# A change to a kernel

A Trainium2 kernel in raw Bass for eight cores. Each change is traced through the code before it is run; then its result is given, and at the end why.

## The inputs

The reference program's inputs, by name, type and shape, before any split over the cores:

~~~text
x: float32 [4, 512, 512]
ctx_1024: float32 [4, 512, 256]
L0_xattn_in_proj_w: float32 [512, 256]
L0_xattn_conv_w: float32 [512, 4]
L0_xattn_conv_b: float32 [512]
L0_xattn_x_proj_w: float32 [48, 512]
L0_xattn_dt_proj_w: float32 [512, 16]
L0_xattn_dt_proj_b: float32 [512]
L0_xattn_A_log: float32 [512, 16]
L0_xattn_D: float32 [512]
L0_ffn_lut: float32 [16]
L0_ffn_gate_idx: int32 [1376, 512]
L0_ffn_up_idx: int32 [1376, 512]
L0_ffn_down_idx: int32 [512, 1376]
~~~

## The kernel

This version passes the check below. Parts that the changes do not touch are left out, as marked.

~~~python
from contextlib import ExitStack
import concourse.bass as bass
import concourse.mybir as mybir
ALU = mybir.AluOpType
ACT = mybir.ActivationFunctionType
AX = mybir.AxisListType
F32 = mybir.dt.float32
F16 = mybir.dt.float16
I32 = mybir.dt.int32
I16 = mybir.dt.int16
P = 128
EPS = 1e-5
INTER = 1376
CORES = 8
def mamba_ffn(nc, ctx_t, x_gate, x_own, win_t, conv_w, conv_b, xproj_t, dt_t, dt_b, a_log, d_skip, lut_rep, shape_c,
              idx_gu, idx_dn, out):
    DM, L = ctx_t.shape
    DI = win_t.shape[1]
    DS = a_log.shape[1]
    DR = dt_t.shape[0]
    KC = conv_w.shape[1]
    NX = xproj_t.shape[1]
    TO, HID = x_own.shape
    ET, KM, TT, ST = DI // P, DM // P, TO // P, HID // P
    OWN = L - TO
    NLUT = 16
    NPAIR = NLUT // 2
    HALF = P // 2
    KG = HID // HALF
    JT = -(-INTER // P)
    NH = 2 * JT
    JD = 5
    NS = NH + JD
    TREE = JT - JD
    GRP = 2
    NGRP = DS // GRP
    DEC_RING = 3
    FAR, EVEN = 2, 6
    HSLOTS = 4
    YSLOTS = 3
    RING = 4
    ACT_LINES = (5, 3, 1, 6, 2, 4, 0)
    LINES = len(ACT_LINES)
    PLANES = NLUT // 2
    def rows(j):
        return min(P, INTER - j * P)
    def width(s):
        return KG * rows(s // 2) if s < NH else 2 * HID
    def gu_col(s):
        return sum(width(t) for t in range(s))
    def units(s):
        return [(c, min(512, width(s) - c)) for c in range(0, width(s), 512)]
    def unit_no(s):
        return sum(len(units(t)) for t in range(s))
    b_d = nc.dram_tensor("b_scratch", [DS, L], F32, kind="Internal").ap()
    ctx = ExitStack()
    with ctx:
        def sem(name):
            return ctx.enter_context(nc.semaphore(name))
        def sb(name, shape, dt=F32, stack=ctx):
            return stack.enter_context(nc.sbuf_tensor(name, shape, dt))
        bank = [ctx.enter_context(nc.psum_tensor(f"bank{i}", [P, 512], F32)) for i in range(8)]
        w_gu = sb("w_gu", [P, 2 * KG * INTER], F16)
        idx_d = sb("idx_d", [P, TREE, HID], I16)
        delta = sb("delta", [P, ET, L])
        du = sb("du", [P, ET, L])
        x1 = sb("x1", [P, TT, HID])
        gz = sb("gz", [P, TT, DI])
        acc_d = sb("acc_d", [P, TT, DI])
        z_t = sb("z_t", [P, TT, DI])
        ct = sb("ct", [P, TT, DS])
        neg_a = sb("neg_a", [P, ET, DS])
        cw = sb("cw", [P, ET, KC])
        vec = sb("vec", [P, 3, ET])
        halves = sb("halves", [P, 2 * ET])
        cb_half, d_half = halves[:, 0:ET], halves[:, ET:2 * ET]
        consts = sb("consts", [P, 2 * P + 2])
        ident, stripe = consts[:, 0:P], consts[:, P:2 * P]
        below, keep = consts[:, 2 * P:2 * P + 1], consts[:, 2 * P + 1:2 * P + 2]
        lut_in = sb("lut_in", [P, NLUT // 2 + NLUT])
        lut_s = sb("lut_s", [P, NLUT // 2 + NLUT])
        lut_half, lut_all = lut_s[:, 0:NLUT // 2], lut_s[:, NLUT // 2:]
        lut_d = sb("lut_d", [P, NPAIR])
        lut_hi16 = sb("lut_hi16", [P, NPAIR], F16)
        lut_parts = sb("lut_parts", [P, PLANES, 2])
        table = sb("table", [P, PLANES, P], F16)
        lut_i = sb("lut_i", [P, 2], I32)
        sc = sb("sc", [P, 8])
        out_scale, tanh_scale = sc[:, 0:1], sc[:, 1:2]
        half = sb("half", [P, ST])
        stats = sb("stats", [P, ST, 6])
        mv = sb("mv", [P, ST, 2])
        zsc = sb("zsc", [P, 4, ST])
        stats2 = sb("stats2", [P, TT, 6])
        mv2 = sb("mv2", [P, TT, 2])
        nsc = sb("nsc", [P, 3, TT])
        zn = x1[:].rearrange("p a (b t) -> p (a b) t", t=TO)
        z_tanh = z_t[:].rearrange("p a (b t) -> p (a b) t", t=TO)
        with ExitStack() as before:
            xpad = sb("xpad", [P, ET, L + KC - 1], stack=before)
            conv_diag = sb("conv_diag", [P, 2, KC, P], stack=before)
            warm = sb("warm", [P, 512], F16, stack=before)
            d_diag = sb("d_diag", [P, ET, P], stack=before)
            u_sb = sb("u_sb", [P, ET, L], stack=before)
            v_half = sb("v_half", [P, ET, L], stack=before)
            v_tanh = sb("v_tanh", [P, ET, L], stack=before)
            xg_sb = sb("xg_sb", [P, ST, HID], stack=before)
            xproj_sb = sb("xproj_sb", [P, ET, NX], stack=before)
            dt_sb = sb("dt_sb", [DR, DI], stack=before)
            xdbl = sb("xdbl", [NX, L], stack=before)
            sb("pad", [P, 564], stack=before)
            ctx_sb = sb("ctx_sb", [P, KM, L], stack=before)
            win_sb = sb("win_sb", [P, KM, DI], stack=before)
        with ExitStack() as scanning:
            sb("under_wd", [P, JD * HID], stack=scanning)
            y_part = sb("y_part", [P, YSLOTS, TT, DI], stack=scanning)
            assert TREE * HID == YSLOTS * TT * DI
            h = sb("h", [P, HSLOTS, ET, L], stack=scanning)
            b_rows = sb("b_rows", [P, 2, GRP, L], stack=scanning)
        wd = sb("wd", [P, JT, 2, HID], F16)
        wd_hi, wd_lo = wd[:, :, 0, :], wd[:, :, 1, :]
        pair = sb("pair", [P, 2, NPAIR, HID])
        bit0 = sb("bit0", [P, 2, HID], I16)
        bits = sb("bits", [P, 3, HID], I16)
        sb("rest", [P, HSLOTS * ET * L + 2 * GRP * L - 2 * NPAIR * HID - 5 * HID // 2])
        with ExitStack() as decoding:
            plane = sb("plane", [P, PLANES, 2 * KG * P], F16, stack=decoding)
            idx_in = sb("idx_in", [P, 2, KG * P], I32, stack=decoding)
            idx_s = sb("idx_s", [P, 2, 2 * KG * P], I16, stack=decoding)
        xn = sb("xn", [P, TT, KG, 2, HALF])
        xt_hi = sb("xt_hi", [P, KG, TO], F16)
        xt_lo = sb("xt_lo", [P, KG, TO], F16)
        g_tanh = sb("g_tanh", [P, RING, TO])
        q_gate = sb("q_gate", [P, RING, TO])
        h_hi = sb("h_hi", [P, JT, TO], F16)
        sb("under_planes", [P, PLANES * KG * P - TT * HID * 2 - KG * TO - 2 * RING * TO - JT * TO // 2])
        out_sb = sb("out_sb", [P, TT, HID])
        h_lo = sb("h_lo", [P, JT, TO], F16)
        names = """warm_ready cw_loaded cb_loaded vec_loaded consts_loaded lut_loaded xg_loaded proj_loaded
            x_loaded
            idxd_loaded half_ready halves_ready proj_half pad_zero setup_act diag_ready skip_diag lut_step table_ready xp_ready xpad_ready v_ready
            vh_ready u_ready xdbl_ready xdbl_copied dt_ready abs_ready relu_ready exp_ready w_ready t_ready ln_ready
            lnt_ready delta_ready du_ready ctt_ready ct_ready ud_ready ud_copied zstat zpow zn_ready ztanh_ready
            gz_ready gzt_ready gz_copied b_stored idx_cast planes_ready plane_free unit_ready unit_copied db_done dec_done scan_done
            ht_ready yp_ready y_even y_odd merged accd_done x1_ready fin_stat npow xn_ready xnt_ready xhi_ready
            xlo_ready
            bit0_ready masks_ready pairs_act line_seven picked level wdhi_ready wdlo_ready gu_ready tanh_ready q_ready
            hs_ready hhi_ready hlo_ready dn_ready out_ready out_stored""".split()
        S = {name: sem(name) for name in names}
        idx_loaded = [sem(f"idx_loaded{i}") for i in range(2)]
        in_loaded = [sem(f"in_loaded{k}") for k in range(KM)]
        conv_step = [sem(f"conv_step{i}") for i in range(2)]
        b_loaded = [sem(f"b_loaded{i}") for i in range(2)]
        block = ctx.enter_context(nc.Block())
        DEC_BANK = (0, 1, 2)
        CONV_BANK = (7, 3, 4, 5)
        CONV_PE = 2
        XP_ORDER = (2, 0, 3, 1)
        U_ORDER = (2, 3, 0, 1)
        V_COUNT = {2: 1, 3: 2, 0: 4, 1: 6}
        WARM = 11
        WARM_TURN = 8
        WARM_SCAN = 16
        WARM_BLOCK = 3
        GU_BANK = (7, 0, 1, 2)
        OUT_PART = ((3, 0, 0, HID), (4, 1, 0, HID // 2), (5, 1, HID // 2, HID))
        TURN_BANK = (3, 4)
        DECAY_BANK = (5, 6, 7)
        IN_SCAN = 2
        TILES = (2,) * 10 + (1,) * 5 + (0,)
        SCAN_STEPS = [IN_SCAN + sum(TILES[:n]) for n in range(DS + 1)]
        assert SCAN_STEPS[DS] == NS and all(TILES[:DS - 1])
        def group(s):
            return sum(s >= SCAN_STEPS[n] for n in range(DS))
        def offset(s):
            g = group(s)
            return sum(width(t) for t in range(SCAN_STEPS[g - 1] if g else 0, s))
        def planes_through(g):
            return PLANES * (IN_SCAN + g)
        GATES = ((0,), (1, 2), (3, 4), (5,), (6, 7), (8, 9), (10,))
        assert len(GATES) == TREE + 1 and [j for g in GATES for j in g] == list(range(JT))
        def idx_count(s):
            return sum(16 if t < NH else 32 for t in range(s % 2, s + 1, 2))
        def decay_bank(n, et):
            return bank[DECAY_BANK[(n * ET + et) % DEC_RING]]
        @block.sync
        def _(sp):
            def load_idx(s):
                if s >= 2:
                    sp.wait_ge(S["idx_cast"], s - 1)
                if s < NH:
                    w = width(s)
                    sp.dma_start(idx_in[:, s % 2, 0:w], idx_gu[:, gu_col(s):gu_col(s) + w])\
                        .then_inc(idx_loaded[s % 2], 16)
                else:
                    j = s - NH
                    for side in range(2):
                        sp.dma_start(idx_in[side * HALF:(side + 1) * HALF, s % 2, :].rearrange("p (a h) -> p a h", a=2),
                                     idx_dn[:, j * HID:(j + 1) * HID].rearrange("(a p) h -> p a h", a=2))\
                            .then_inc(idx_loaded[s % 2], 16)
            for k in range(KM):
                sp.dma_start(ctx_sb[:, k, :], ctx_t[k * P:(k + 1) * P, :]).then_inc(in_loaded[k], 16)
                sp.dma_start(win_sb[:, k, :], win_t[k * P:(k + 1) * P, :]).then_inc(in_loaded[k], 16)
            sp.dma_start(xproj_sb[:], xproj_t.rearrange("(t p) k -> p t k", p=P)).then_inc(S["proj_loaded"], 16)
# ... lines 205 to 214 left out
            for g in range(NGRP):
                if g >= 2:
                    for s in range(SCAN_STEPS[(g - 2) * GRP], SCAN_STEPS[(g - 1) * GRP]):
                        if s + 2 < NS:
                            load_idx(s + 2)
                    sp.wait_ge(S["db_done"], (g - 1) * GRP)
                sp.dma_start(b_rows[:, g % 2], b_d[g * GRP:(g + 1) * GRP, :].partition_broadcast(P))\
                    .then_inc(b_loaded[g % 2], 16)
                if g == 1:
                    load_idx(3)
# ... lines 225 to 235 left out
        @block.gpsimd
        def _(pool):
            pool.memset(half[:], -0.5).then_inc(S["half_ready"], 1)
            for et in range(ET):
                pool.memset(xpad[:, et, 0:KC - 1], 0.0).then_inc(S["pad_zero"], 1)
            pool.wait_ge(S["cb_loaded"], 16)
            pool.tensor_scalar(cb_half, vec[:, 0, :], 0.5, 1.0, ALU.mult, ALU.mult).then_inc(S["halves_ready"], 1)
            pool.wait_ge(S["proj_loaded"], 32)
            pool.tensor_scalar(xproj_sb[:], xproj_sb[:], 0.5, 1.0, ALU.mult, ALU.mult).then_inc(S["proj_half"], 1)
            pool.wait_ge(S["vec_loaded"], 48)
            pool.tensor_scalar(d_half, vec[:, 2, :], 0.5, 1.0, ALU.mult, ALU.mult).then_inc(S["halves_ready"], 1)
            pool.wait_ge(S["consts_loaded"], 16)
            pool.wait_ge(S["halves_ready"], 2)
            for et in range(ET):
                pool.tensor_scalar(d_diag[:, et, :], ident, d_half[:, et:et + 1], 1.0, ALU.mult, ALU.mult)\
                    .then_inc(S["skip_diag"], 1)
            pool.wait_ge(S["zstat"], ST + 3)
            pool.wait_ge(S["half_ready"], 1)
            pool.tensor_tensor(zsc[:, 2, :], zsc[:, 0, :], half[:], ALU.pow).then_inc(S["zpow"], 1)
            pool.wait_ge(S["zpow"], 1)
            pool.tensor_scalar(zsc[:, 3, :], zsc[:, 2, :], 0.5, 1.0, ALU.mult, ALU.mult).then_inc(S["zpow"], 1)
            pool.wait_ge(S["zpow"], 2)
            for st in range(ST):
                pool.tensor_scalar(zn[:, st, :], xg_sb[:, st, 0:TO], zsc[:, 1, st:st + 1], zsc[:, 3, st:st + 1],
                                   ALU.add, ALU.mult).then_inc(S["zn_ready"], 1)
            pool.dma_start(idx_d[:], idx_dn[:, JD * HID:].rearrange("p (j h) -> p j h", j=TREE)).then_inc(S["idxd_loaded"], 16)
            def state(n):
                g = n // GRP
                if n == 1:
                    pool.wait_ge(S["db_done"], 1)
                else:
                    pool.wait_ge(S["planes_ready"], planes_through(n - 1))
                if n % GRP == 0:
                    pool.wait_ge(b_loaded[g % 2], 16 * (g // 2 + 1))
                if n >= HSLOTS:
                    pool.wait_ge(S["ht_ready"], (n - HSLOTS + 1) * TT)
                pool.tensor_tensor(h[:, n % HSLOTS], du[:],
                                   b_rows[:, g % 2, n % GRP:n % GRP + 1, :].to_broadcast([P, ET, L]),
                                   ALU.mult).then_inc(S["db_done"], 1)
            def add(n):
                pool.wait_ge(S["yp_ready"], (n + 1) * TT)
                if n == 0:
                    pool.wait_ge(S["ud_copied"], TT)
                if n % 2 == 0:
                    if n >= 2:
                        pool.wait_ge(S["y_even"], 16 * (n // 2))
                    pool.dma_start(acc_d[:], y_part[:, n % YSLOTS], accum_op=ALU.add).then_inc(S["y_even"], 16)
                else:
                    if n >= 5:
                        pool.wait_ge(S["y_odd"], 16 * ((n - 3) // 2))
                    pool.dma_start(z_t[:], y_part[:, n % YSLOTS], accum_op=ALU.add).then_inc(S["y_odd"], 16)
            def merge():
                pool.wait_ge(S["yp_ready"], (DS - 1) * TT)
                pool.wait_ge(S["planes_ready"], planes_through(DS - 1))
                pool.wait_ge(S["y_even"], 16 * (DS // 2 - 1))
                pool.tensor_tensor(acc_d[:], acc_d[:], y_part[:, (DS - 2) % YSLOTS], ALU.add).then_inc(S["merged"], 1)
                pool.wait_ge(S["merged"], 1)
                pool.wait_ge(S["y_odd"], 16 * (DS // 2 - 2))
                for tt in range(TT):
                    pool.tensor_tensor(acc_d[:, tt], acc_d[:, tt], z_t[:, tt], ALU.add).then_inc(S["merged"], 1)
            pool.wait_ge(S["zn_ready"], ST)
            for n in range(1, DS):
                state(n)
                if n >= 2 and n != 3:
                    add(n - 2)
            merge()
            for tt in range(TT):
                pool.wait_ge(S["fin_stat"], 6 * tt + 6)
                pool.tensor_tensor(nsc[:, 2, tt:tt + 1], nsc[:, 0, tt:tt + 1], half[:, tt:tt + 1], ALU.pow)\
                    .then_inc(S["npow"], 1)
            def low_down(j):
                pool.wait_ge(S["wdhi_ready"], j + 1)
                pool.tensor_tensor(wd_lo[:, JD + j, :], pair[:, j % 2, 0, :], wd_hi[:, JD + j, :], ALU.subtract)\
                    .then_inc(S["wdlo_ready"], 1)
            for j in range(TREE):
                low_down(j)
        @block.scalar
        def _(act):
            act.dma_start(cw[:], conv_w.rearrange("(t p) k -> p t k", p=P)).then_inc(S["cw_loaded"], 16)
            act.dma_start(consts[:], shape_c).then_inc(S["consts_loaded"], 16)
            act.dma_start(lut_in[:], lut_rep).then_inc(S["lut_loaded"], 16)
            act.preload_act_table_set("exp_and_others")
            with nc.allow_non_contiguous_dma(reason="512 numbers each"):
                act.dma_start(vec[:, 0, :], conv_b.rearrange("(t p) -> p t", p=P)).then_inc(S["cb_loaded"], 16)
                act.wait_ge(in_loaded[KM - 1], 32)
                act.dma_start(vec[:, 1, :], dt_b.rearrange("(t p) -> p t", p=P)).then_inc(S["vec_loaded"], 16)
                act.dma_start(vec[:, 2, :], d_skip.rearrange("(t p) -> p t", p=P)).then_inc(S["vec_loaded"], 16)
            act.dma_start(neg_a[:], a_log.rearrange("(t p) n -> p t n", p=P)).then_inc(S["vec_loaded"], 16)
            def copy_unit(s, i):
                c, w = units(s)[i]
                k = unit_no(s) + i
                act.wait_ge(S["unit_ready"], k + 1)
                if s < NH:
                    act.copy(w_gu[:, gu_col(s) + c:gu_col(s) + c + w], bank[DEC_BANK[k % 3]][:, 0:w])\
                        .then_inc(S["unit_copied"], 1)
                else:
                    r = slice(i * HALF, (i + 1) * HALF)
                    act.copy(wd_hi[r, s - NH, :], bank[DEC_BANK[k % 3]][0:HALF, :])
                    act.copy(wd_lo[r, s - NH, :], bank[DEC_BANK[k % 3]][HALF:P, :]).then_inc(S["unit_copied"], 1)
            def copy_units(s):
                for i in range(len(units(s))):
                    copy_unit(s, i)
            def cast(s):
                act.wait_ge(idx_loaded[s % 2], idx_count(s))
                w, g, c = width(s), group(s), offset(s)
                if g >= 2:
                    act.wait_ge(S["planes_ready"], planes_through(g - 2))
                act.activation(idx_s[:, g % 2, c:c + w], idx_in[:, s % 2, 0:w], ACT.Identity, bias=below)\
                    .then_inc(S["idx_cast"], 1)
            def decay(r):
                n, et = r // ET, r % ET
                if r >= DEC_RING:
                    act.wait_ge(S["scan_done"], r - DEC_RING + 1)
                if n == 0:
                    act.wait_ge(S["delta_ready"], et + 1)
                act.activation(decay_bank(n, et)[:], delta[:, et, :], ACT.Exp,
                               scale=neg_a[:, et, n:n + 1]).then_inc(S["dec_done"], 1)
            def weigh(n):
                m = n - YSLOTS
                if n == 0:
                    act.wait_ge(S["ct_ready"], 1)
                if n == 1:
                    act.wait_ge(S["gz_ready"], 1)
                    part = z_t
                else:
                    part = y_part[:, n % YSLOTS]
                if m >= 0 and m % 2 == 0:
                    act.wait_ge(S["y_even"], 16 * (m // 2 + 1))
                if m >= 3 and m % 2 == 1:
                    act.wait_ge(S["y_odd"], 16 * ((m - 1) // 2))
                for tt in range(TT):
# ... lines 367 to 391 left out
            for et in range(ET):
# ... lines 393 to 396 left out
                act.activation(delta[:, et, :], bank[CONV_BANK[et]][:], ACT.Relu, bias=vec[:, 1, et:et + 1])\
                    .then_inc(S["relu_ready"], 1)
                act.wait_ge(S["abs_ready"], et + 1)
                act.activation(v_half[:, et, :], v_half[:, et, :], ACT.Exp, scale=-1.0).then_inc(S["exp_ready"], 1)
                act.wait_ge(S["exp_ready"], et + 1)
                act.activation(v_tanh[:, et, :], v_half[:, et, :], ACT.Identity, bias=1.0).then_inc(S["w_ready"], 1)
                act.activation(du[:, et, :], v_half[:, et, :], ACT.Ln, bias=1.0).then_inc(S["ln_ready"], 1)
            act.activation(neg_a[:], neg_a[:], ACT.Exp).then_inc(S["setup_act"], 1)
            act.wait_ge(S["setup_act"], 1)
            act.mul(neg_a[:], neg_a[:], -1.0).then_inc(S["setup_act"], 1)
            act.wait_ge(S["ctt_ready"], 1)
            act.copy(ct[:], bank[6][:, 0:TT * NX].rearrange("p (t k) -> p t k", k=NX)[:, :, DR + DS:NX])\
                .then_inc(S["ct_ready"], 1)
            act.wait_ge(S["ct_ready"], 1)
            for r in range(DEC_RING):
                decay(r)
            copy_units(0)
            cast(2)
            act.preload_act_table_set("exp_and_others")
            act.wait_ge(S["zn_ready"], ST)
            act.activation(z_tanh, zn, ACT.Tanh).then_inc(S["ztanh_ready"], 1)
            for n in range(DS):
                for r in range(n * ET + DEC_RING, (n + 1) * ET):
                    decay(r)
                if n and TILES[n] == 1:
                    cast(SCAN_STEPS[n])
                if n:
                    own = range(SCAN_STEPS[n - 1], SCAN_STEPS[n])
                    for s in own:
                        for k in range(len(units(s))):
                            if (s, k) != (own[0], 0):
                                copy_unit(s, k)
                            if (s, k) == (own[0], 1) and TILES[n] == 2:
                                cast(SCAN_STEPS[n] + 1)
                if n == 0:
                    for tt in range(TT):
                        act.wait_ge(S["ud_ready"], tt + 1)
                        act.copy(acc_d[:, tt, :], bank[TURN_BANK[tt]][:]).then_inc(S["ud_copied"], 1)
                    copy_units(1)
                    cast(3)
# ... lines 437 to 447 left out
            def line(j, k):
                if j >= 2 and k == 6:
                    act.wait_ge(S["picked"], 2 * (j - 1))
                if j >= 2 and k == 4:
                    act.wait_ge(S["level"], j - 1)
                if j >= 2 and k == 0:
                    act.wait_ge(S["wdlo_ready"], j - 1)
                act.activation(pair[:, j % 2, k, :], bit0[:, j % 2, :], ACT.Identity, scale=lut_d[:, k:k + 1],
                               bias=lut_all[:, 2 * k:2 * k + 1]).then_inc(S["pairs_act"], 1)
            def high_down(j):
                act.wait_ge(S["level"], j + 1)
                if j == 0:
                    act.wait_ge(S["scan_done"], DS * ET)
                    act.wait_ge(S["merged"], 1 + TT)
                act.copy(wd_hi[:, JD + j, :], pair[:, j % 2, 0, :]).then_inc(S["wdhi_ready"], 1)
            def gate(j):
                r = rows(j)
                act.wait_ge(S["gu_ready"], j + 1)
                if j >= RING:
                    act.wait_ge(S["q_ready"], j - RING + 1)
                act.activation(g_tanh[0:r, j % RING, :], bank[GU_BANK[j % 4]][0:r, 0:TO], ACT.Tanh,
                               scale=tanh_scale[0:r, :]).then_inc(S["tanh_ready"], 1)
            def high_h(j):
                r = rows(j)
                act.wait_ge(S["hs_ready"], j + 1)
                act.copy(h_hi[0:r, j, :], q_gate[0:r, j % RING, :]).then_inc(S["hhi_ready"], 1)
# ... lines 474 to 504 left out
        def _(dve):
# ... lines 506 to 545 left out
            def planes(g, first, last, qs=range(PLANES)):
                w = sum(width(s) for s in range(first, last))
                c = offset(first)
                dve.wait_ge(S["idx_cast"], last)
                for q in qs:
                    if g and q + 1 < PLANES:
                        dve.wait_ge(S["plane_free"], (PLANES - 1) * (g - 1) + q + 1)
                    elif g:
                        dve.wait_ge(S["unit_ready"], unit_no(SCAN_STEPS[g - 1]))
                    dve.tensor_scalar(plane[:, q, c:c + w], idx_s[:, g % 2, c:c + w], float(q), None,
                                      ALU.is_equal).then_inc(S["planes_ready"], 1)
            def take(i):
                et = U_ORDER[i]
                dve.wait_ge(S["vh_ready"], V_COUNT[et])
                dve.scalar_tensor_tensor(u_sb[:, et, :], v_tanh[:, et, :], 1.0, delta[:, et, :],
                                         ALU.add, ALU.mult).then_inc(S["u_ready"], 1)
            dve.wait_ge(S["pad_zero"], ET)
            dve.wait_ge(S["cb_loaded"], 16)
            for et in range(CONV_PE, ET):
                dve.wait_ge(S["xpad_ready"], XP_ORDER.index(et) + 1)
                dve.tensor_scalar(delta[:, et, :], xpad[:, et, 0:L], cw[:, et, 0:1], vec[:, 0, et:et + 1],
                                  ALU.mult, ALU.add).then_inc(conv_step[et - CONV_PE], 1)
                for k in range(1, KC):
                    dve.wait_ge(conv_step[et - CONV_PE], k)
                    dve.scalar_tensor_tensor(delta[:, et, :], xpad[:, et, k:k + L], cw[:, et, k:k + 1],
                                             delta[:, et, :], ALU.mult, ALU.add).then_inc(conv_step[et - CONV_PE], 1)
            take(0)
            take(1)
            planes(0, 0, 1, range(1))
            take(2)
            planes(0, 0, 1, range(1, 5))
            take(3)
            planes(0, 0, 1, range(5, PLANES))
            dve.wait_ge(S["xg_loaded"], 16)
            for st in range(ST):
                dve.bn_stats(stats[:, st, :], xg_sb[:, st, :]).then_inc(S["zstat"], 1)
            dve.wait_ge(S["zstat"], ST)
            for st in range(ST):
                m = dve.bn_aggr(mv[:, st, :], stats[:, st, :])
            m.then_inc(S["zstat"], 1)
            dve.wait_ge(S["zstat"], ST + 1)
            dve.tensor_scalar(zsc[:, 0, :], mv[:, :, 1], EPS, None, ALU.add).then_inc(S["zstat"], 1)
            dve.tensor_scalar(zsc[:, 1, :], mv[:, :, 0], -1.0, None, ALU.mult).then_inc(S["zstat"], 1)
            planes(0, 1, 2, range(5))
            def rounding(et):
                dve.wait_ge(S["w_ready"], et + 1)
                dve.scalar_tensor_tensor(v_tanh[:, et, :], v_tanh[:, et, :], 1.0, v_half[:, et, :],
                                         ALU.subtract, ALU.subtract).then_inc(S["t_ready"], 1)
            def less_rounding(et):
                dve.wait_ge(S["t_ready"], et + 1)
                dve.wait_ge(S["relu_ready"], et + 1)
                dve.tensor_tensor(delta[:, et, :], delta[:, et, :], v_tanh[:, et, :], ALU.subtract)\
                    .then_inc(S["lnt_ready"], 1)
            def plus_log(et):
                dve.wait_ge(S["ln_ready"], et + 1)
                dve.wait_ge(S["lnt_ready"], et + 1)
                dve.tensor_tensor(delta[:, et, :], delta[:, et, :], du[:, et, :], ALU.add)\
                    .then_inc(S["delta_ready"], 1)
            def delta_u(et):
                dve.wait_ge(S["delta_ready"], et + 1)
                dve.scalar_tensor_tensor(du[:, et, :], delta[:, et, :], 0.5, u_sb[:, et, :],
                                         ALU.mult, ALU.mult).then_inc(S["du_ready"], 1)
            FILL = ((5,), (6,), (7,), ())
            for et in range(ET):
                rounding(et)
                planes(0, 1, 2, FILL[et][:1])
                if et == ET - 1:
                    delta_u(et - 1)
                less_rounding(et)
                planes(0, 1, 2, FILL[et][1:])
                if 0 < et < ET - 1:
                    delta_u(et - 1)
                plus_log(et)
            delta_u(ET - 1)
            dve.wait_ge(S["du_ready"], ET)
            dve.wait_ge(S["ud_ready"], TT)
            dve.wait_ge(b_loaded[0], 16)
            dve.tensor_tensor(h[:, 0], du[:], b_rows[:, 0, 0:1, :].to_broadcast([P, ET, L]), ALU.mult)\
                .then_inc(S["db_done"], 1)
            def scans(n):
                dve.wait_ge(S["db_done"], n + 1)
                for et in range(ET):
                    dve.wait_ge(S["dec_done"], n * ET + et + 1)
                    dve.tensor_tensor_scan(h[:, n % HSLOTS, et, :], decay_bank(n, et)[:],
                                           h[:, n % HSLOTS, et, :], 0.0, ALU.mult, ALU.add).then_inc(S["scan_done"], 1)
            def lowest_bit(j):
                if j == 0:
                    dve.wait_ge(S["idxd_loaded"], 16)
                    dve.wait_ge(S["db_done"], DS)
                if j >= 2:
                    dve.wait_ge(S["pairs_act"], (j - 1) * LINES)
                    dve.wait_ge(S["line_seven"], j - 1)
                dve.tensor_scalar(bit0[:, j % 2, :], idx_d[:, j, :], 1, None, ALU.bitwise_and)\
                    .then_inc(S["bit0_ready"], 1)
            def line_seven(j):
                dve.wait_ge(S["bit0_ready"], j + 1)
                if j < 2:
                    dve.wait_ge(S["ht_ready"], (DS - 2 + 2 * j) * TT)
                else:
                    dve.wait_ge(S["picked"], 2 * (j - 2) + 1)
                dve.tensor_scalar(pair[:, j % 2, NPAIR - 1, :], bit0[:, j % 2, :], lut_d[:, NPAIR - 1:NPAIR],
                                  lut_all[:, NLUT - 2:NLUT - 1], ALU.mult, ALU.add).then_inc(S["line_seven"], 1)
            def mask(j, i):
                if j >= 1:
                    if i < 2:
                        dve.wait_ge(S["picked"], 2 * (j - 1) + i + 1)
                    else:
                        dve.wait_ge(S["level"], j)
                dve.tensor_scalar(bits[:, i, :], idx_d[:, j, :], 2 << i, None, ALU.bitwise_and)\
                    .then_inc(S["masks_ready"], 1)
            def select(j, i):
                k = NPAIR >> (i + 1)
                dst = pair[:, j % 2].rearrange("p (k two r) w -> p k two r w", two=2, r=1 << i)
                if i == 0:
                    dve.wait_ge(S["pairs_act"], (j + 1) * LINES)
                    dve.wait_ge(S["line_seven"], j + 1)
                else:
                    dve.wait_ge(S["picked"], 2 * j + i)
                dve.wait_ge(S["masks_ready"], 3 * j + i + 1)
                dve.copy_predicated(dst[:, :, 0, 0, :], bits[:, i:i + 1, :].to_broadcast([P, k, HID]),
                                    dst[:, :, 1, 0, :]).then_inc(S["level"] if i == 2 else S["picked"], 1)
                if i == 0 and j:
                    for k in GATES[j - 1]:
                        low_h(k)
                if i == 0 and j + 2 < TREE:
                    if j:
                        lowest_bit(j + 2)
                    line_seven(j + 2)
                if i and j + 1 < TREE:
                    mask(j + 1, i - 1)
                if i == 2 and j + 1 < TREE:
                    mask(j + 1, 2)
            def gate(j):
                r = rows(j)
                dve.wait_ge(S["tanh_ready"], j + 1)
                if j >= RING:
                    dve.wait_ge(S["hlo_ready"], j - RING + 1)
                dve.scalar_tensor_tensor(q_gate[0:r, j % RING, :], g_tanh[0:r, j % RING, :], 1.0,
                                         bank[GU_BANK[j % 4]][0:r, 0:TO], ALU.add, ALU.mult).then_inc(S["q_ready"], 1)
                dve.wait_ge(S["q_ready"], j + 1)
                dve.scalar_tensor_tensor(q_gate[0:r, j % RING, :], bank[GU_BANK[j % 4]][0:r, TO:2 * TO], 2.0 ** -42,
                                         q_gate[0:r, j % RING, :], ALU.mult, ALU.mult).then_inc(S["hs_ready"], 1)
            def low_h(j):
                r = rows(j)
                dve.wait_ge(S["hhi_ready"], j + 1)
                dve.tensor_tensor(h_lo[0:r, j, :], q_gate[0:r, j % RING, :], h_hi[0:r, j, :], ALU.subtract)\
                    .then_inc(S["hlo_ready"], 1)
            def normal(tt):
                dve.wait_ge(S["unit_ready"], unit_no(NS))
                dve.wait_ge(S["npow"], tt + 1)
                dve.tensor_scalar(xn[:, tt], x1[:, tt].rearrange("p (g w) -> p g w", w=HALF).unsqueeze(2)
                                  .broadcast_to([P, KG, 2, HALF]), nsc[:, 1, tt:tt + 1], nsc[:, 2, tt:tt + 1],
                                  ALU.add, ALU.mult).then_inc(S["xn_ready"], 1)
            for n in range(DS):
# ... lines 700 to 702 left out
                if n == 0:
                    dve.wait_ge(S["ztanh_ready"], 1)
                    dve.scalar_tensor_tensor(zn, z_tanh, 1.0, zn, ALU.add, ALU.mult).then_inc(S["gz_ready"], 1)
                if TILES[n]:
                    planes(n + 1, SCAN_STEPS[n], SCAN_STEPS[n + 1])
            dve.wait_ge(S["ct_ready"], 1)
            dve.wait_ge(S["gz_copied"], TT)
            dve.wait_ge(S["x_loaded"], 16)
# ... lines 711 to 759 left out
        def _(pe):
            def decode(s):
                g, c0 = group(s), offset(s)
                for i, (c, w) in enumerate(units(s)):
                    k = unit_no(s) + i
                    last = s + 1 == SCAN_STEPS[g] and i + 1 == len(units(s))
                    if k >= 3:
                        pe.wait_ge(S["unit_copied"], k - 2)
                    for q in range(PLANES):
                        if i == 0 and g and s == SCAN_STEPS[g - 1]:
                            pe.wait_ge(S["planes_ready"], planes_through(g - 1) + q + 1)
                        if i == 0 and g == 0:
                            pe.wait_ge(S["planes_ready"], s * PLANES + q + 1)
                        if s == 0 and i == 0:
                            pe.wait_ge(S["table_ready"], 1)
                        m = pe.matmul(bank[DEC_BANK[k % 3]][:, 0:w], table[:, q, :], plane[:, q, c0 + c:c0 + c + w],
                                      start=(q == 0), stop=(q == PLANES - 1))
                        if last and q + 1 < PLANES:
                            m.then_inc(S["plane_free"], 1)
                    m.then_inc(S["unit_ready"], 1)
            pe.wait_ge(S["warm_ready"], 1)
            for _ in range(WARM):
                pe.matmul(bank[0][:], warm[:, 0:P], warm[:], start=True, stop=True)
            def project(k, et):
                m = pe.matmul(bank[3 + et][:], win_sb[:, k, et * P:(et + 1) * P], ctx_sb[:, k, :],
                              start=(k == 0), stop=(k == KM - 1))
                if k == KM - 1:
                    m.then_inc(S["xp_ready"], 1)
            def convolve(et, ks):
                if 0 in ks:
                    pe.wait_ge(S["diag_ready"], 1)
                    pe.wait_ge(S["xpad_ready"], XP_ORDER.index(et) + 1)
                for k in ks:
                    m = pe.matmul(bank[CONV_BANK[et]][:], conv_diag[:, et, k, :], xpad[:, et, k:k + L],
                                  start=(k == 0), stop=(k == KC - 1))
                if KC - 1 in ks:
                    m.then_inc(S["v_ready"], 1)
            for k in range(KM - 1):
                pe.wait_ge(in_loaded[k], 32)
                for et in XP_ORDER:
                    project(k, et)
            pe.wait_ge(in_loaded[KM - 1], 32)
            for et in XP_ORDER[:ET - 1]:
                project(KM - 1, et)
            pe.wait_ge(S["pad_zero"], ET)
            convolve(0, range(0, 2))
            project(KM - 1, XP_ORDER[ET - 1])
            convolve(0, range(2, KC))
            convolve(1, range(KC))
            pe.wait_ge(S["proj_loaded"], 32)
            pe.wait_ge(S["proj_half"], 1)
            pe.wait_ge(S["xpad_ready"], ET)
            for i, et in enumerate(U_ORDER):
                pe.wait_ge(S["u_ready"], i + 1)
                m = pe.matmul(bank[6][0:NX, :], xproj_sb[:, et, :], u_sb[:, et, :],
                              start=(i == 0), stop=(i == ET - 1))
            m.then_inc(S["xdbl_ready"], 1)
            pe.wait_ge(S["xdbl_copied"], 2)
            for et in range(ET):
                if et < CONV_PE:
                    pe.wait_ge(S["vh_ready"], V_COUNT[et])
                pe.matmul(bank[CONV_BANK[et]][:], dt_sb[:, et * P:(et + 1) * P], xdbl[0:DR, :],
                          start=True, stop=True).then_inc(S["dt_ready"], 1)
            for tt in range(TT):
                m = pe.transpose(bank[6][:, tt * NX:(tt + 1) * NX], xdbl[:, OWN + tt * P:OWN + (tt + 1) * P],
                                 ident[0:NX, 0:NX])
            m.then_inc(S["ctt_ready"], 1)
            decode(0)
            pe.wait_ge(S["skip_diag"], ET)
            pe.wait_ge(S["u_ready"], ET)
            pe.wait_ge(S["relu_ready"], ET)
            for tt in range(TT):
                for et in range(ET):
                    m = pe.matmul(bank[TURN_BANK[tt]][:, et * P:(et + 1) * P], u_sb[:, et, OWN + tt * P:OWN + (tt + 1) * P],
                                  d_diag[:, et, :], start=True, stop=True)
                m.then_inc(S["ud_ready"], 1)
            decode(1)
            def turn_gate(tt):
                pe.wait_ge(S["gz_ready"], 1)
                pe.wait_ge(S["yp_ready"], tt + 1)
                for st in range(ST):
                    m = pe.transpose(bank[TURN_BANK[tt]][:, st * P:(st + 1) * P], zn[:, st, tt * P:(tt + 1) * P], ident)
                m.then_inc(S["gzt_ready"], 1)
            def turn(n):
                for tt in range(TT):
                    if n == 0:
                        pe.wait_ge(S["ud_copied"], tt + 1)
                    elif n == 1:
                        pe.wait_ge(S["gz_copied"], tt + 1)
                    else:
                        pe.wait_ge(S["yp_ready"], (n - 1) * TT + tt + 1)
                    for et in range(ET):
                        if tt == 0:
                            if n == 0 and et:
                                keep_busy(WARM_BLOCK)
                            pe.wait_ge(S["scan_done"], n * ET + et + 1)
                        m = pe.transpose(bank[TURN_BANK[tt]][:, et * P:(et + 1) * P],
                                         h[:, n % HSLOTS, et, OWN + tt * P:OWN + (tt + 1) * P], ident)
                    m.then_inc(S["ht_ready"], 1)
            def keep_busy(count):
                k = unit_no(IN_SCAN)
                pe.wait_ge(S["unit_copied"], k - 2)
                for _ in range(count):
                    pe.matmul(bank[DEC_BANK[k % 3]][:], table[:, 0, :], table[:, 0:4, :].rearrange("p q c -> p (q c)"),
                              start=True, stop=True)
            keep_busy(WARM_SCAN)
            for n in range(DS):
                turn(n)
                for s in range(SCAN_STEPS[n], SCAN_STEPS[n + 1]):
                    decode(s)
                if n == 0:
                    for tt in range(TT):
                        turn_gate(tt)
            pe.wait_ge(S["accd_done"], TT)
            for _ in range(WARM_TURN):
                pe.matmul(bank[GU_BANK[0]][:], table[:, 0, :], table[:, 0:4, :].rearrange("p q c -> p (q c)"),
                          start=True, stop=True)
            for tt in range(TT):
                pe.wait_ge(S["xn_ready"], tt + 1)
                for g in range(KG // 2):
                    for a in range(2):
                        m = pe.matmul(bank[3 + g][:, (a * TT + tt) * P:(a * TT + tt + 1) * P],
                                      xn[:, tt, 2 * g + a].rearrange("p two w -> p (two w)"), ident, is_transpose=True,
                                      start=(tt == 0 and a == 0), stop=(tt == TT - 1 and a == 1))
                    if tt == TT - 1:
                        m.then_inc(S["xnt_ready"], 1)
            def gate_up(j):
                r = rows(j)
                if j == 0:
                    pe.wait_ge(S["unit_copied"], unit_no(NS))
                if j >= 4:
                    pe.wait_ge(S["hs_ready"], j - 3)
# ... lines 892 to 897 left out
                for k, (part, g, i) in enumerate(order):
                    v, ready = both[i]
                    c0 = gu_col(2 * j + part)
                    if j == 0 and part == 0:
                        pe.wait_ge(ready, g // 2 + 1)
                    m = pe.matmul(bank[GU_BANK[j % 4]][0:r, part * TO:(part + 1) * TO],
# ... lines 904 to 906 left out
            def down(j, part):
                r = rows(j)
                b, tt, c0, c1 = OUT_PART[part]
                toks = slice(tt * P, (tt + 1) * P)
                for i, (v, w) in enumerate(((h_hi, wd_hi), (h_lo, wd_hi), (h_hi, wd_lo))):
                    m = pe.matmul(bank[b][:, 0:c1 - c0], v[0:r, j, toks], w[0:r, j, c0:c1],
                                  start=(j == 0 and i == 0), stop=(j == JT - 1 and i == 2))
                if j == JT - 1:
                    m.then_inc(S["dn_ready"], 1)
            def down_waits(j):
                pe.wait_ge(S["hlo_ready"], j + 1)
                if j >= JD:
                    pe.wait_ge(S["wdlo_ready"], j - JD + 1)
                if j == 0:
                    pe.wait_ge(S["xlo_ready"], KG // 2)
# ... lines 922 to 932 left out
def build(nc, shapes):
    args = [nc.dram_tensor(f"in_{k}", shape, dt, kind="ExternalInput").ap() for k, shape, dt in shapes]
    out = nc.dram_tensor("out_0", [256, 512], F32, kind="ExternalOutput").ap()
    mamba_ffn(nc, *args, out)
def kernel(x, ctx_1024, L0_xattn_in_proj_w, L0_xattn_conv_w, L0_xattn_conv_b, L0_xattn_x_proj_w,
# ... lines 938 to 943 left out
    def lay(a):
        return np.ascontiguousarray(np.asarray(a))
# ... lines 946 to 963 left out
    lut_rep = lay(np.concatenate([np.concatenate([np.tile(lut[:nl], (half, 1)), np.tile(lut[nl:], (half, 1))], axis=0),
                                  np.tile(lut, (part, 1))], axis=1))
# ... lines 966 to 979 left out
    for core in range(2 * nb):
# ... lines 981 to 993 left out
    for core in range(2 * nb):
# ... lines 995 to 998 left out
~~~

## The check

Each version is built for the chip and then run in the instruction-level simulator with its race detector on. The run must end, and the outputs must be finite and agree with the reference within bounds. A version can fail by a data race, a semaphore race, a deadlock, NaN or inf, wrong values, a read of memory that it has not written, or a refusal by the build. The simulator fills memory that was never written with NaN and refuses most reads of bytes that still belong to an earlier tile.

## Change 1, to the kernel above

~~~diff
--- before.py
+++ after.py
@@ -140,7 +140,7 @@
             x_loaded
             idxd_loaded half_ready halves_ready proj_half pad_zero setup_act diag_ready skip_diag lut_step table_ready xp_ready xpad_ready v_ready
             vh_ready u_ready xdbl_ready xdbl_copied dt_ready abs_ready relu_ready exp_ready w_ready t_ready ln_ready
-            lnt_ready delta_ready du_ready ctt_ready ct_ready ud_ready ud_copied zstat zpow zn_ready ztanh_ready
+            lnt_ready delta_ready du_ready first_block ctt_ready ct_ready ud_ready ud_copied zstat zpow zn_ready ztanh_ready
             gz_ready gzt_ready gz_copied b_stored idx_cast planes_ready plane_free unit_ready unit_copied db_done dec_done scan_done
             ht_ready yp_ready y_even y_odd merged accd_done x1_ready fin_stat npow xn_ready xnt_ready xhi_ready
             xlo_ready
@@ -294,6 +294,12 @@
                 for tt in range(TT):
                     pool.tensor_tensor(acc_d[:, tt], acc_d[:, tt], z_t[:, tt], ALU.add).then_inc(S["merged"], 1)
             pool.wait_ge(S["zn_ready"], ST)
+            pool.wait_ge(b_loaded[0], 16)
+            pool.wait_ge(S["ud_ready"], TT)
+            for et in range(ET - 1):
+                pool.wait_ge(S["du_ready"], et + 1)
+                pool.tensor_tensor(h[:, 0, et, :], du[:, et, :], b_rows[:, 0, 0, :], ALU.mult)\
+                    .then_inc(S["first_block"], 1)
             for n in range(1, DS):
                 state(n)
                 if n >= 2 and n != 3:
@@ -620,11 +626,16 @@
             dve.wait_ge(S["du_ready"], ET)
             dve.wait_ge(S["ud_ready"], TT)
             dve.wait_ge(b_loaded[0], 16)
-            dve.tensor_tensor(h[:, 0], du[:], b_rows[:, 0, 0:1, :].to_broadcast([P, ET, L]), ALU.mult)\
+            dve.tensor_tensor(h[:, 0, ET - 1, :], du[:, ET - 1, :], b_rows[:, 0, 0, :], ALU.mult)\
                 .then_inc(S["db_done"], 1)
             def scans(n):
-                dve.wait_ge(S["db_done"], n + 1)
+                if n:
+                    dve.wait_ge(S["db_done"], n + 1)
                 for et in range(ET):
+                    if n == 0 and et < ET - 1:
+                        dve.wait_ge(S["first_block"], et + 1)
+                    elif n == 0:
+                        dve.wait_ge(S["db_done"], 1)
                     dve.wait_ge(S["dec_done"], n * ET + et + 1)
                     dve.tensor_tensor_scan(h[:, n % HSLOTS, et, :], decay_bank(n, et)[:],
                                            h[:, n % HSLOTS, et, :], 0.0, ALU.mult, ALU.add).then_inc(S["scan_done"], 1)
@@ -827,7 +838,7 @@
             decode(0)
             pe.wait_ge(S["skip_diag"], ET)
             pe.wait_ge(S["u_ready"], ET)
-            pe.wait_ge(S["relu_ready"], ET)
+            pe.wait_ge(S["relu_ready"], ET - 1)
             for tt in range(TT):
                 for et in range(ET):
                     m = pe.matmul(bank[TURN_BANK[tt]][:, et * P:(et + 1) * P], u_sb[:, et, OWN + tt * P:OWN + (tt + 1) * P],
~~~

### Trace

1. The diff by hunk.
 - Names: adds semaphore `first_block`.
 - Pool: after `zn_ready`, waits on `b_loaded[0]`, `ud_ready` and `du_ready`, then ET - 1 multiplies into `h[:, 0, et, :]` from `du` and `b_rows[:, 0, 0, :]`, each incrementing `first_block`.
 - DVE: its multiply for state 0 shrinks to block ET - 1 and still increments `db_done`. `scans(0)` waits per block on `first_block`, then `db_done`.
 - PE: the wait before the skip matmuls into `TURN_BANK` drops from `relu_ready` ET to ET - 1.

2. Sizes. `out` is [256, 512], so TO = 256, TT = 2, HID = 512. JT = 11, JD = 5, TREE = 6, and `assert TREE * HID == YSLOTS * TT * DI` gives DI = 512, ET = 4. Whole [P, 512] banks are activated from `delta[:, et, :]`, so L = 512. The length of `TILES` gives DS = 16. KC comes from the input; `convolve(0, range(2, KC))` together with the final `if KC - 1 in ks` needs KC of at least 3, and 4 is the usual width.

3. Semaphore counts. Pool increments `first_block` to 1, 2, 3 for et 0, 1, 2. DVE waits on 1, 2, 3 and then on `db_done` 1 for et 3. State 0 contributes one `db_done`; `state(1)` to `state(15)` contribute 15 more, giving 16 for `lowest_bit`'s `db_done` DS. `state(1)` waits on `db_done` 1, which DVE supplies without needing `first_block`. Each semaphore's increments have a fixed order: `db_done` 1 is DVE's, and Pool starts the next only after it. No semaphore fault.

4. Can the new waits form a cycle? Pool now waits on `ud_ready` 2 (PE), `du_ready` 3 (DVE) and `b_loaded[0]` (SP). PE reaches `ud_ready` after `decode(0)`, `skip_diag` 4 (Pool, issued earlier), `u_ready` 4 and `relu_ready` 3. DVE reaches `du_ready` 3 through ACT's Ln of block 2. None of these printed waits needs `first_block` or later Pool work. Closed.

5. The PE wait. `TURN_BANK = (3, 4)` and `CONV_BANK = (7, 3, 4, 5)`: banks 3 and 4 hold blocks 1 and 2. Their Relus are the second and third increments, so `relu_ready` 3 covers both. Block 3 is in bank 5, which the skip matmuls do not touch. The lines around the abs step (393 to 396) are left out; only those could hold another reader of the banks. On the printed lines, the lowered wait covers the banks it must.

6. Operand legality. Pool reads `du` and `b_rows` and writes `h`, all SBUF F32, with shapes [P, 512] throughout. The DVE form is likewise [P, 512] in SBUF. `b_rows[:, 0, 0, :]` is written by the first SP load and guarded by `b_loaded[0]` 16 on both engines. Legal.

7. Which old bytes lie under `h[:, 0, et, :]`? `h` shares storage with the `before` stack. Offsets are in 4-byte words from the common base, with KC = 4. In `before`: `xpad` takes 4 x 515 = 2060, `conv_diag` 2 x 4 x 128 = 1024 to 3084, `warm` 256 to 3340, `d_diag` 512 to 3852, `u_sb` 2048 to 5900, `v_half` 2048 to 7948. In `scanning`: `under_wd` takes 2560 and `y_part` 3 x 2 x 512 = 3072 to 5632, so `h` starts at 5632. Any 32-byte padding in `before` moves the end of `u_sb` only upward.
 - `h` block 0: 5632 to 6144
 - `h` block 1: 6144 to 6656
 - `h` block 2: 6656 to 7168
 - `h` block 3: 7168 to 7680
 Without that padding `u_sb` block 3 is 5388 to 5900, so `h` block 0 covers at least its columns 244 to 511. With KC = 3 `u_sb` would still end at 5640, above 5632.

8. `v_half` under blocks 0 to 2. Without that padding block e of `v_half` starts at 5900 + 512e. `h` block 0 touches `v_half` 0; block 1 touches 0 and 1; block 2 touches 1 and 2 (6924 to 7436). The Pool write for et waits on `du_ready` et + 1. `delta_u(et)` waits on `delta_ready` et + 1, whose `plus_log` waits on `ln_ready` and `lnt_ready` et + 1. The former closes ACT's Ln read of `v_half`, the latter follows `t_ready` and so `rounding(et)`'s read. `v_half` is covered for all three trips.

9. Is `u_sb` block 3 finished with when Pool writes `h` block 0? Its readers are the projection matmul, the skip matmuls and `delta_u(3)`, which reads `u_sb[:, et, :]` with et = 3. The PE readers are closed by `pool.wait_ge(S["ud_ready"], TT)`, since PE issued the projection matmuls earlier and the Trainium skill's TensorE page says matmuls complete in program order. For `delta_u(3)`, the DVE sequence is:
 - et = 1 trip: `delta_u(0)`, giving `du_ready` 1
 - et = 2 trip: `delta_u(1)`, giving 2
 - et = 3 trip: `rounding(3)`, `delta_u(2)` giving 3, `less_rounding(3)`, `plus_log(3)`
 - after the loop: `delta_u(ET - 1)`, giving 4
 Pool's first multiply waits only for `du_ready` 1. The read that gives 4 comes about two trips later.

10. Could another Pool wait imply `du_ready` 4? `zn_ready` is Pool's own count and rests on `zstat`, issued on DVE before `rounding(0)`. `ud_ready` rests on `decode(0)`, `skip_diag`, `u_ready` 4 and `relu_ready` 3; none follows `delta_u(3)`, which even needs ACT's fourth Ln. `b_loaded[0]` is an SP load whose preceding lines (205 to 214) are left out; on the printed lines it carries no tie to `du_ready`. Even the last Pool block waits only on 3. The write of 5632 to 5900 and DVE's read of the same words are therefore unordered. The earlier code had `dve.wait_ge(S["du_ready"], ET)` before any write to `h[:, 0]`; the moved blocks lost it.

11. Effect in values: if Pool goes first, `delta_u(3)` multiplies by products in place of u for at least columns 244 to 511 of channel block 3, giving wrong `du` there. The missing order itself holds on every schedule.

12. Remaining places. `h` block 3 on DVE keeps `du_ready` 4 and `ud_ready` 2. `scans(0)` reads Pool's blocks after `first_block`. `state(1)` writes slot 1 (7680 to 9728, over `v_half` block 3 and `v_tanh`) after `db_done` 1, which follows `du_ready` 4. These hold.

13. Weighing: counts, banks and operands close. The single finding is Pool's `h[:, 0, 0, :]` write against DVE's `delta_u(3)` read of `u_sb[:, 3, 244:]`. The forecast is that the race detector reports this overlap first, ahead of any comparison of values.

Verdict before the run: it fails with a data race (chance of passing: 6 in 100).

### Result

The version failed with a data race.

~~~text
RaceCondition: Single-core race (core 0)
READ(u_sb) without proper synchronization with prior op WRITE(h) which is Pool instruction #25, but this READ is only synchronized with Pool instructions through #12.
Prior Instruction I-178 :  PL TensorTensor wait:S[du_ready]>=1 out=[dt.float32@h_set:[[8192, 128], [1, 512]]] in=[dt.float32@du_set:[[2048, 128], [1, 512]], dt.float32@b_rows_set:[[2048, 128], [1, 512]]] op=AluOpType.mult  update:S[first_block]++1
Current Instruction I-1049 : DVE TensorScalarPtr wait:S[delta_ready]>=4 out=[dt.float32@du_set+1536:[[2048, 128], [1, 512]]] in=[dt.float32@delta_set+1536:[[2048, 128], [1, 512]], 0.5, dt.float32@u_sb_set+1536:[[2048, 128], [1, 512]]] op0=AluOpType.mult reverse0=False op1=AluOpType.mult reverse1=False apply_transpose=False is_tensor_scalar_addr=False is_scalar_tensor_tensor=True is_tensor_tensor_scan=False negate_second_output=False  update:S[du_ready]++1
~~~

## Trying a fix

Step 9 found it: Pool #25, waiting on `du_ready` 1, writes `h` block 0 over `u_sb` block 3, which I-1049 (offset 1536, `delta_ready` 4) reads. The split set it off. Only block 0 overlaps `u_sb`, so DVE should take it; blocks 1 to 3 fit Pool.

~~~diff
--- before.py
+++ after.py
@@ -297,5 +297,5 @@
             pool.wait_ge(b_loaded[0], 16)
             pool.wait_ge(S["ud_ready"], TT)
-            for et in range(ET - 1):
+            for et in range(1, ET):
                 pool.wait_ge(S["du_ready"], et + 1)
                 pool.tensor_tensor(h[:, 0, et, :], du[:, et, :], b_rows[:, 0, 0, :], ALU.mult)\
@@ -627,5 +627,5 @@
             dve.wait_ge(S["ud_ready"], TT)
             dve.wait_ge(b_loaded[0], 16)
-            dve.tensor_tensor(h[:, 0, ET - 1, :], du[:, ET - 1, :], b_rows[:, 0, 0, :], ALU.mult)\
+            dve.tensor_tensor(h[:, 0, 0, :], du[:, 0, :], b_rows[:, 0, 0, :], ALU.mult)\
                 .then_inc(S["db_done"], 1)
             def scans(n):
@@ -633,6 +633,6 @@
                     dve.wait_ge(S["db_done"], n + 1)
                 for et in range(ET):
-                    if n == 0 and et < ET - 1:
-                        dve.wait_ge(S["first_block"], et + 1)
+                    if n == 0 and et:
+                        dve.wait_ge(S["first_block"], et)
                     elif n == 0:
                         dve.wait_ge(S["db_done"], 1)
~~~

DVE writes block 0 after `du_ready` 4, so `delta_u(3)` has finished. Pool's blocks 1 to 3 lie above `u_sb`, over `v_half` blocks 0 to 3, and `du_ready` 2, 3 and 4 close those reads. `first_block` still reaches 3, now matched by scans of et 1 to 3, and `db_done` keeps its count. The new risk is Pool's block 3 over `v_half` 3, covered by `du_ready` 4. Left-out lines around the lowered `relu_ready` wait could hide a second fault. Chance of passing: 90 in 100.

The patched version passed the check.

The run confirms that the three edits together remove the reported race and uncover no other fault; the patched version was not run on a chip. It cures the fault: DVE's write of `h` block 0 waits for `du_ready` 4, and Pool's blocks start above `u_sb`. It gives up the early product of block 0. The first scan loses nothing by that: in change 1, too, it stood on DVE behind `dve.wait_ge(S["du_ready"], ET)`. The lowered `relu_ready` wait was not tested alone.

## Why change 1 failed

Bytes reused under another name need every old access to them, read or write, ordered before the new write. The rule comes from the code and the message. Before the change, `dve.wait_ge(S["du_ready"], ET)` stood ahead of the whole `h[:, 0]` write. A chip would be exposed too: the Trainium skill's overview has the engines synchronise only through semaphores, and a Pool write landing first would give wrong `du` (not run).

The trace in hindsight. The forecast was right, and by the real cause. Steps 7, 9 and 10 decided it. One step overstates. Step 5 says of the left-out lines 393 to 396 that "only those could hold another reader of the banks", but lines 367 to 391 and 506 to 545 are left out as well. Its closing of the lowered `relu_ready` wait therefore rests on unseen lines. The patched version keeps that lowered wait, so the check raised nothing against it. The word addresses rest on an assumed KC of 4, though step 7 also covers 3, where `u_sb` does end at 5640. Step 2 is wrong that the `convolve` lines need KC of at least 3: with KC = 2, `convolve(0, range(0, 2))` already holds the last tap and increments `v_ready`, and `convolve(0, range(2, KC))` does nothing. `u_sb` would then end below `h`; but the input list gives `L0_xattn_conv_w` as [512, 4], which rules out KC = 2. The value damage in step 11 was not run.

To carry over. When a whole-buffer write is split into blocks released by per-block counts, list by address every old tensor under each new block, and check that the waits before the write cover every old access to those bytes, which may belong to a different block index.
